# A change to a kernel

A Trainium2 kernel in raw Bass. Each change is traced through the code before it is run; then its result is given, and at the end why.

## The inputs

From the reference program:

~~~python
kernel_name = 'mk_conv_attn_hybrid_d2_conv_nchw128_r4_a0959e'
~~~

The reference program's inputs, by name, type and shape:

~~~text
x: float32 [32, 32, 16, 25]
L0_conv_A_learned: float32 [25, 25]
L0_conv_A_flat: float32 [25, 25]
L0_conv_A_intra: float32 [25, 25]
L0_conv_A_inter: float32 [25, 25]
L0_conv_Wgc: float32 [32, 32]
L0_conv_bn_gc: float32 [4, 32]
L0_conv_Wb1: float32 [8, 32]
L0_conv_bn_b1: float32 [4, 8]
L0_conv_Wt1: float32 [8, 8, 5]
L0_conv_bn_t1: float32 [4, 8]
L0_conv_Wb2: float32 [8, 32]
L0_conv_bn_b2: float32 [4, 8]
L0_conv_Wt2: float32 [8, 8, 5]
L0_conv_bn_t2: float32 [4, 8]
L0_conv_Wb3: float32 [8, 32]
L0_conv_bn_b3: float32 [4, 8]
L0_conv_bn_p3: float32 [4, 8]
L0_conv_Wb4: float32 [8, 32]
L0_conv_bn_b4: float32 [4, 8]
L1_attn_rotation_params: float32 [1024]
L1_attn_entangle_params: float32 [1024]
L1_attn_Wq: float32 [32, 32]
L1_attn_Wk: float32 [32, 32]
L1_attn_Wv: float32 [32, 32]
L1_ffn_W: float32 [32, 32]
L1_ffn_V: float32 [32, 32]
L1_ffn_gamma: float32 [32]
L1_ffn_beta: float32 [32]
~~~

## The kernel

This version passes the check below. Parts that the changes do not touch are left out, as marked.

~~~python
from contextlib import ExitStack
import numpy as np
import concourse.bass as bass
from concourse import mybir
F32 = mybir.dt.float32
BF16 = mybir.dt.bfloat16
I32 = mybir.dt.int32
ALU = mybir.AluOpType
ACT = mybir.ActivationFunctionType
B, C, T, V = 32, 32, 16, 25
N = T * V
NB = 4
G = B // NB
PAIRS = G // 2
P = NB * C
BR, CB, K = 4, C // 4, 5
CH = C // 2
TT, MT = 4, 100
OUTER = (-2, -1, 1, 2)
PAD = 4 * V
EPS = 1e-5
L = 10
NC = N // L
BLOCKS = ((0, 1), (1, 4), (4, 7), (7, 10))
COLS = G * NC
HALF = COLS // 2
FULL = N // P
TAIL = N - FULL * P
TILES = NB * FULL + 1
UNITS = (TILES + 1) // 2
ADDS = NB * (FULL - 1)
PROB = TILES * N
RB = 8
TWO_ONES = float(np.frombuffer(np.uint32(0x3F803F80).tobytes(), np.float32)[0])
ARENA = 12600
MEET = (2.0 ** -18) ** 2
COLUMNS = {}
def _place(at, *entries):
    for name, width in entries:
        COLUMNS[name] = (at, width)
        at += width
    return at
LATE_W = _place(0, ("center", P), ("mean", P), ("wT", P), ("w", P), ("vT", P), ("avg4", P), ("tail_ones", P),
                ("mix", P), ("branch", P), ("taps", 2 * P), ("middle", P), ("rotT", P), ("wqT", P), ("entT", P),
                ("wkT", P), ("wvT", P), ("sel", C))
ALL_W = _place(LATE_W, ("al", MT), ("alT", MT), ("intraT", MT), ("interT", MT), ("flatT", MT), ("ident", P),
               ("bn_g", 3), ("bn_b", 3), ("bn_m", 3), ("bn_v", 3), ("keep", 3), ("pass", 3), ("not_first", 1),
               ("third", 1), ("gamma", 1), ("beta", 1), ("eps", 1), ("ones", C))
def build(nc, x_tok, x, consts, out):
    with ExitStack() as ctx:
        def sb(name, shape, dt=F32):
            return ctx.enter_context(nc.sbuf_tensor(name, shape, dt))
        def sem(name):
            return ctx.enter_context(nc.semaphore(name))
        cst = sb("cst", [P, ALL_W])
        def c_(name, rows=P):
            o, w = COLUMNS[name]
            return cst[0:rows, o:o + w]
        t0 = sb("t0", [P, G, N])
        vst = sb("vst", [P, G, P * FULL + C])
        ka, kb, qa, qb = ([sb(f"{name}{h}", [P, NB, N], BF16) for h in range(2)] for name in ("ka", "kb", "qa", "qb"))
        ul = sb("ul", [P, 2, L, G // 2, NC])
        yb = sb("yb", [P, L + 1, G, NC])
        ys, yd = (sb(name, [P, G, NC])[:, :, :] for name in ("ys", "yd"))
        outs = sb("outs", [P, G, N])
        arena = sb("arena", [P, ARENA])
        vb = sb("vb", [P, 2, 4 * P])
        prep = sb("prep", [P, 2 * P + 5 * MT])
        small = sb("small", [P, 64])
# ... lines 70 to 72 left out
        ps = ctx.enter_context(nc.psum_tensor("ps", [P, 8, 512], F32))
# ... lines 74 to 78 left out
        def piece(width, dt=F32):
            a = arena[:, cut[0]:cut[0] + width]
            cut[0] += width
            return a if dt == F32 else a.bitcast(dt)
        xks = piece(2 * TT * P).rearrange("p (g n) -> p g n", g=2)
        xk = [xks[:, h, :] for h in range(2)]
# ... lines 85 to 88 left out
        mx, ts = y0, y4
        at_1 = max(cut[0], PROB)
        cut[0] = at_1
        rstd = [piece(N) for _ in range(2)]
# ... lines 93 to 99 left out
        sqk, sqq = sq, rstd
        assert max(cut[0], at_1 + PROB + N) <= ARENA
        prob = [arena[:, o:o + PROB].rearrange("p (k n) -> p k n", k=TILES) for o in (0, at_1)]
        rden = arena[:, at_1 + PROB:at_1 + PROB + N]
# ... lines 104 to 106 left out
        dka, dqa, dkb, dqb = (nc.dram_tensor(name, [G, P, n * N], BF16, kind="Internal").ap()
                              for name, n in (("dka", 4), ("dqa", 4), ("dkb", 2), ("dqb", 2)))
        de = nc.dram_tensor("de", [PAIRS, P, N], BF16, kind="Internal").ap()
        def col(n, w=1, rows=P):
            return small[0:rows, n:n + w]
        rowsum, dmax, dln, dcol = (col(n, 1, MT) for n in range(4))
        bn_ln, bn_r, bn_s, bn_ms, bn_h = (col(4 + 3 * n, 3) for n in range(5))
        bn_s2, bn_h2 = col(19, 3), col(22, 3)
        mv, tot, nvar, lnv, rsv, scl, nshf, okc = (
            col(25, 2), col(27, 2), *(col(n) for n in range(29, 35)))
        S_GC, S_Z, S_POST = 0, 1, 2
        K_AT, Q_AT = (0, 1, 2), (1, 2, 0)
        early_in, late_in, x_tok_in, x_in, one_rows, e_stored, out_done = (
            sem(n) for n in ("early_in", "late_in", "x_tok_in", "x_in", "one_rows",
                             "e_stored", "out_done"))
        kq_stored = [sem("kq_stored0"), sem("kq_stored1")]
        operands_in = [sem("operands_in0"), sem("operands_in1")]
        zeroed, abs_done, dve_c, act_c, pe_c, mlo_ready, prep_done = (
            sem(n) for n in ("zeroed", "abs_done", "dve_c", "act_c", "pe_c", "mlo_ready", "prep_done"))
        (v_mixed, y0_ready, mixed, y_ready, branched, zp_ready, mx_ready, u_ready, u_act, pooled, tapped, ts_ready,
         t0_ready) = (
            sem(n) for n in ("v_mixed", "y0_ready", "mixed", "y_ready", "branched", "zp_ready", "mx_ready",
                             "u_ready", "u_act", "pooled", "tapped", "ts_ready", "t0_ready"))
        (centered, sq_ready, var_done, ln_ready, rstd_ready, xl_ready, kq_done, k1_ready, q1_ready, rk_ready,
         rq_ready, seconds, parts_ready, v_done, v_ready, e_done, es_ready, e_step, e_ready) = (
            sem(n) for n in ("centered", "sq_ready", "var_done", "ln_ready", "rstd_ready", "xl_ready", "kq_done",
                             "k1_ready", "q1_ready", "rk_ready", "rq_ready", "seconds", "parts_ready", "v_done",
                             "v_ready", "e_done", "es_ready", "e_step", "e_ready"))
        (s_done, e1_done, p_ready, part_sum, psum_used, sums_done, vb_ready, pv_done, rden_ready, nrm_ready,
         t1_ready) = (
            sem(n) for n in ("s_done", "e1_done", "p_ready", "part_sum", "psum_used", "sums_done", "vb_ready",
                             "pv_done", "rden_ready", "nrm_ready", "t1_ready"))
        wc_done, wc_ready, centered2, sq2_ready, var2_done, ln2_ready, rs2_ready, wx_done, u2_ready, stat_ready = (
            sem(n) for n in ("wc_done", "wc_ready", "centered2", "sq2_ready", "var2_done", "ln2_ready", "rs2_ready",
                             "wx_done", "u2_ready", "stat_ready"))
        bn_c, bn_pe, bn_act, primed, cmp_c, cmp_pe, flag_ok, added = (
            sem(n) for n in ("bn_c", "bn_pe", "bn_act", "primed", "cmp_c", "cmp_pe", "flag_ok", "added"))
        start_ok = [sem("start_ok0"), sem("start_ok1")]
        seeded = [sem("seeded0"), sem("seeded1")]
        pre = [sem("pre0"), sem("pre1")]
        y_ok = [sem("y_ok0"), sem("y_ok1")]
        CREDIT = 2
        CREDIT1 = 1
        CREDIT_DMA = 16
        OUT_G = 2
        SLOT = HALF
        PRIMED = 3 * SLOT
        PRIME_ORDER = (3, 7, 0, 4, 1, 5, 6, 2)
        LAST_STEP_ADDS = L + 1
        def by_step(t, s):
            return t[:, :, :].rearrange("p g (c s) -> p s (g c)", s=L)[:, bass.ds(s, 1), :].rearrange("p o n -> p (o n)")
        NORM_BANKS = (6, 7)
        LAST_BANKS = {G - 2: (0, 1), G - 1: (2, 3)}
        def step_slot(h, s):
            bank, o = (3, 0) if s == 0 else ((s - 1) // 3, SLOT * ((s - 1) % 3))
            return ps[:, 4 * h + bank, o:o + SLOT]
        def block_of(s):
            return next(n for n, (lo, hi) in enumerate(BLOCKS) if lo <= s < hi)
        def y_half(h, s):
            return yb[:, s, 4 * h:4 * h + 4, :].rearrange("p g c -> p (g c)")
        def apart(eng):
            eng.wait_ge(early_in, 16)
        def tiles(u):
            return 2 * u, min(2 * u + 2, TILES)
        def slot(par, u):
            return (par * UNITS + u) % 2
        ACT_TAPS = (2, 3)
        def tap_input(par, j, k):
            o = PAD + V * OUTER[k] * (j + 1)
            return tap_in[par][j][C * k:C * k + C, :], zp[par][C * j:C * j + C, o:o + N]
        def at(t, g):
            return t[:, bass.ds(g, 1), :].rearrange("p o n -> p (o n)")
        block = ctx.enter_context(nc.Block())
        @block.sync
        def _(sp):
            sp.dma_start(cst[:, LATE_W:], consts[:, LATE_W:]).then_inc(early_in, 16)
            def load_tokens(i):
                sp.dma_start(xks[0:MT], x_tok[2 * i:2 * i + 2].rearrange("g p n -> p g n")).then_inc(x_tok_in, 16)
            def store(i):
                for par in range(2):
                    g = 2 * i + par
                    sp.wait_ge(parts_ready, 2 * g + 2)
                    kpp, qpp = kp[par], qp[par]
                    for scratch, lo, hi, part in (
                            (dka, 0, 2, kpp[:, 0:1].to_broadcast([P, 2, N])),
                            (dka, 2, 4, kpp[:, 1:2].to_broadcast([P, 2, N])),
                            (dqa, 0, 2, qpp[:, 1:3]), (dqa, 2, 4, qpp[:, 1:3]),
                            (dkb, 0, 2, kpp[:, 0:3:2]),
                            (dqb, 0, 2, qpp[:, 0:2])):
                        sp.dma_start(scratch[bass.ds(g, 1), :, N * lo:N * hi].rearrange("o p (s n) -> (o p) s n", n=N),
                                     part).then_inc(kq_stored[par], 16)
                sp.wait_ge(e_ready, i + 1 + CREDIT1)
                sp.dma_start(de[bass.ds(i, 1)].rearrange("o p n -> p (o n)"), ep[:, 2, :]).then_inc(e_stored, 16)
            def load_operands(i, par):
                g = 2 * i + par
                sp.wait_ge(kq_stored[par], 96 * i + 96 + CREDIT_DMA)
                sp.wait_ge(e_stored, 16 * i + 16 + CREDIT_DMA)
                for dst, scratch, n in ((ka, dka, 4), (qa, dqa, 4), (kb, dkb, 2), (qb, dqb, 2)):
                    sp.dma_start(dst[par][0:n * C, :, :], scratch[bass.ds(g, 1)].rearrange(
                        "o (b c) (s n) -> (c s) (o b) n", b=NB, n=N)).then_inc(operands_in[par], 16)
                rows = de[bass.ds(i, 1)].rearrange("o (g h b r) n -> g h r (o b) n", g=2, h=2, b=NB)
                for h, (dst, row) in enumerate(((kb, 2 * C), (qb, 2 * C + 3))):
                    sp.dma_start(dst[par][row:row + 3, :, :], rows[par, h, 0:3]).then_inc(operands_in[par], 16)
# ... lines 210 to 230 left out
            def store_output(sums):
                for h in range(2):
                    sp.wait_ge(added, LAST_STEP_ADDS * (sums - 1) + L + h)
                    for g in range(4 * h, 4 * h + 4, OUT_G):
                        sp.dma_start(out[g:g + OUT_G].rearrange("g p n -> p g n"),
                                     outs[:, g:g + OUT_G, :]).then_inc(out_done, 16)
                sp.wait_ge(out_done, 16 * (G // OUT_G) * sums)
# ... lines 238 to 242 left out
        def _(pool):
            fills = [(zp[h][:, o:o + PAD], 0.0) for h in range(2) for o in (0, PAD + N)]
            fills += [(t[h][64:96, :, :].rearrange("p b n -> p (b n)").bitcast(F32), v)
                      for t, v in ((kb, 0.0), (qb, TWO_ONES)) for h in range(2)]
            for n, (t, v) in enumerate(fills):
                if n:
                    pool.wait_ge(zeroed, n)
                nc.gpsimd.memset(t, v).then_inc(zeroed, 1)
            pool.wait_ge(zeroed, len(fills))
            pool.wait_ge(early_in, 16)
            def square_parts(i):
                a, b, f = (ep[:, s, :] for s in range(3))
                pool.wait_ge(es_ready, 2 * i + 2 + CREDIT)
                pool.wait_ge(e_stored, 16 * i + CREDIT_DMA)
                nc.gpsimd.tensor_tensor(a, es, c_("not_first").to_broadcast([P, N]), ALU.mult).then_inc(e_step, 1)
                pool.wait_ge(e_step, 3 * i + 1)
                nc.gpsimd.tensor_tensor(es, es, a, ALU.add).then_inc(e_step, 1)
                pool.wait_ge(e_step, 3 * i + 2)
                nc.gpsimd.tensor_tensor(b, es, c_("third").to_broadcast([P, N]), ALU.mult).then_inc(e_step, 1)
                pool.wait_ge(e_step, 3 * i + 3)
                nc.gpsimd.tensor_tensor(f, es, b, ALU.add).then_inc(e_ready, 1)
            def values(g, par):
                nc.gpsimd.tensor_copy(vb[:, par, 0:P * FULL],
                                      vst[:, bass.ds(g, 1), 0:P * FULL].rearrange("p o n -> p (o n)"))
                nc.gpsimd.tensor_tensor(
                    vb[:, par, P * FULL:].rearrange("p (b c) -> p b c", b=NB),
                    vst[:, bass.ds(g, 1), P * FULL:].to_broadcast([P, NB, C]),
                    c_("tail_ones").rearrange("p (b c) -> p b c", b=NB), ALU.mult).then_inc(vb_ready, 1)
            square_parts(0)
            for par in range(2):
                values(par, par)
            with pool.Fori(1, PAIRS) as i:
                square_parts(i)
            with pool.Fori(0, PAIRS - 1) as i:
                for par in range(2):
                    pool.wait_ge(pv_done, 2 * i + par + 1)
                    apart(pool)
                    values(2 * i + 2 + par, par)
        @block.scalar
        def _(act):
# ... lines 283 to 294 left out
            def y_relu(i):
                for par in range(2):
                    act.wait_ge(mixed, 2 * i + par + 1)
                    nc.scalar.activation(y4[par], ps[:, 2 * par + 1, 0:N], ACT.Relu, bias=bn_h2[:, S_GC:S_GC + 1],
                                         scale=bn_s2[:, S_GC:S_GC + 1]).then_inc(y_ready, 1)
            def branches(i):
                for par in range(2):
                    act.wait_ge(branched, 2 * i + par + 1)
                    for lo, hi, f in ((0, 96, ACT.Relu), (96, P, ACT.Identity)):
                        last = nc.scalar.activation(zp[par][lo:hi, PAD:PAD + N], ps[lo:hi, 2 * par, 0:N], f,
                                                    bias=bn_h2[lo:hi, S_Z:S_Z + 1], scale=bn_s2[lo:hi, S_Z:S_Z + 1])
                    last.then_inc(zp_ready, 1)
                for par in range(2):
                    act.wait_ge(zp_ready, 2 * i + par + 1)
                    for k in ACT_TAPS:
                        last = nc.scalar.copy(*tap_input(par, 1, k))
                    last.then_inc(u_act, 1)
            def t_relu(i):
                for par in range(2):
                    g = 2 * i + par
                    act.wait_ge(ts_ready, g + 1)
                    nc.scalar.activation(at(t0, g), ts[par], ACT.Relu,
                                         bias=bn_h2[:, S_POST:S_POST + 1]).then_inc(t0_ready, 1)
            def squares(i):
                for par in range(2):
                    act.wait_ge(centered, 2 * i + par + 1)
                    nc.scalar.activation(sq[par], ps[:, 4 + 2 * par, 0:N], ACT.Square).then_inc(sq_ready, 1)
            def inverse_roots(i):
                for par in range(2):
                    act.wait_ge(var_done, 2 * i + par + 1)
                    nc.scalar.activation(rstd[par], ps[:, 5 + 2 * par, 0:N], ACT.Ln,
                                         bias=c_("eps")).then_inc(ln_ready, 1)
                for par in range(2):
                    act.wait_ge(ln_ready, 2 * i + par + 1)
                    nc.scalar.activation(rstd[par], rstd[par], ACT.Exp, scale=-0.5).then_inc(rstd_ready, 1)
            def kq_firsts(i):
                for par in range(2):
                    g = 2 * i + par
                    act.wait_ge(kq_done, g + 1)
                    act.wait_ge(kq_stored[par], 96 * i + CREDIT_DMA)
                    for parts, slot, s, n, ready in ((kp, K_AT[0], sqk, 4, k1_ready), (qp, Q_AT[0], sqq, 5, q1_ready)):
                        nc.scalar.copy(parts[par][:, slot, :], ps[:, n + 2 * par, 0:N])
                        nc.scalar.activation(s[par], ps[:, n + 2 * par, 0:N], ACT.Square).then_inc(ready, 1)
            def v_and_squares(i):
                for par in range(2):
                    g = 2 * i + par
                    act.wait_ge(v_done, g + 1)
                    nc.scalar.copy(at(vst, g), ps[:, 4 + 2 * par, 0:P * FULL + C]).then_inc(v_ready, 1)
                    act.wait_ge(e_done, g + 1)
                    act.wait_ge(e_ready, i + 1)
                    lo, hi = 2 * C * par, 2 * C * (par + 1)
                    nc.scalar.copy(es[lo:hi], ps[lo:hi, 5 + 2 * par, 0:N]).then_inc(es_ready, 1)
            y_relu(0)
            branches(0)
# ... lines 349 to 357 left out
            def inner(g, par, u):
                act.wait_ge(s_done, UNITS * g + u + 1)
                lo, hi = tiles(u)
                o = 2 * slot(par, u)
                nc.scalar.activation(prob[par][:, lo:hi, :], ps[:, o:o + hi - lo, 0:N], ACT.Exp,
                                     scale=2.0).then_inc(e1_done, 1)
            def outer(g, par, u):
                act.wait_ge(e1_done, UNITS * g + u + 1)
                lo, hi = tiles(u)
                p = prob[par][:, lo:hi, :]
                nc.scalar.activation(p, p, ACT.Exp).then_inc(p_ready, 1)
            def norm2(g, step, banks=NORM_BANKS):
                if step == 0:
                    act.wait_ge(centered2, g + 1)
                    nc.scalar.activation(sq2, ps[:, banks[0], 0:N], ACT.Square).then_inc(sq2_ready, 1)
                elif step == 1:
                    act.wait_ge(var2_done, g + 1)
                    if g > 0:
                        act.wait_ge(u2_ready, g)
                    nc.scalar.activation(rs2, ps[:, banks[0], 0:N], ACT.Ln, bias=c_("eps")).then_inc(ln2_ready, 1)
                else:
                    act.wait_ge(ln2_ready, g + 1)
                    nc.scalar.activation(rs2, rs2, ACT.Exp, scale=-0.5).then_inc(rs2_ready, 1)
            def weights(g, par):
                since = g if isinstance(g, int) else G
                if since > 1:
                    act.wait_ge(pv_done, g - 1)
                for u in range(UNITS):
                    if since == 1 and u == 2:
                        for h in range(2):
                            act.wait_ge(kq_stored[h], 96 * PAIRS + CREDIT_DMA)
                    inner(g, par, u)
                    if u:
                        outer(g, par, u - 1)
                    elif since > 0:
                        outer(g - 1, 1 - par, UNITS - 1)
                    if u in (0, 1) and since > 2:
                        norm2(g - 3, u + 1)
                    if u == 4 and since > 1:
                        norm2(g - 2, 0)
            for step, first, end in ((squares, 0, 2), (inverse_roots, 2, 3), (kq_firsts, 3, 5),
                                     (v_and_squares, 5, UNITS)):
                step(PAIRS - 1)
                for u in range(first, end):
                    inner(0, 0, u)
                    if u:
                        outer(0, 0, u - 1)
            for g in range(1, G):
                weights(g, g % 2)
            outer(G - 1, 1, UNITS - 1)
            for step in range(1, 3):
                norm2(G - 3, step)
            for g in (G - 2, G - 1):
                for step in range(3):
                    norm2(g, step, LAST_BANKS[g])
            act.wait_ge(bn_c, 3)
            nc.scalar.activation(lnv, nvar, ACT.Ln, bias=c_("eps"), scale=-1.0).then_inc(bn_act, 1)
            act.wait_ge(bn_act, 1)
            nc.scalar.activation(rsv, lnv, ACT.Exp, scale=-0.5).then_inc(bn_act, 1)
            nc.scalar.preload_act_table_set("sigmoid_and_others")
            def step(h, s):
                nc.scalar.activation(y_half(h, s + 1), step_slot(h, s), ACT.Sigmoid).then_inc(y_ok[h], 1)
            def steps(base):
                for s in range(L):
                    for h in range(2):
                        act.wait_ge(pre[h], base + s)
                        step(h, s)
            for h in range(2):
                act.wait_ge(seeded[h], 1)
                step(h, 0)
            for s in range(1, L):
                for h in range(2):
                    act.wait_ge(pre[h], s)
                    step(h, s)
            act.wait_ge(cmp_c, 1)
            steps(L)
            act.wait_ge(flag_ok, 1)
            with act.If(act.value_load(flag[0:1, 0:1], min_val=0, max_val=1) != 0):
                with act.Fori(0, NC - 1) as k:
                    steps(2 * L + L * k)
        @block.vector
        def _(dve):
            count = [0]
            def link(ins, s=dve_c, c=count):
                c[0] += 1
                ins.then_inc(s, 1)
                dve.wait_ge(s, c[0])
            dve.wait_ge(early_in, 16)
            dve.wait_ge(abs_done, 1)
            link(nc.vector.tensor_scalar(dmax, rowsum, 1e-6, None, ALU.max))
            dve.wait_ge(act_c, 4)
            link(nc.vector.tensor_scalar(dd, c_("ident", MT)[:, 0:MT], dcol, None, ALU.mult))
            dve.wait_ge(pe_c, 1)
            link(nc.vector.scalar_tensor_tensor(out=ia, in0=ps[0:MT, 2, 0:MT], scalar=dcol,
                                                in1=c_("ident", MT)[:, 0:MT], op0=ALU.mult, op1=ALU.add))
            dve.wait_ge(pe_c, 3)
            nc.vector.tensor_copy(mlo[:, 0, :], ps[0:MT, 2, 0:MT])
            link(nc.vector.tensor_copy(t2, ps[0:MT, 3, 0:MT]))
            dve.wait_ge(pe_c, 4)
            nc.vector.tensor_copy(mlo[:, 1, :], ps[0:MT, 0, 0:MT]).then_inc(mlo_ready, 1)
            link(nc.vector.tensor_tensor(bn_s, bn_r, c_("bn_g"), ALU.mult))
            link(nc.vector.tensor_tensor(bn_ms, bn_s, c_("bn_m"), ALU.mult))
            link(nc.vector.tensor_tensor(bn_h, c_("bn_b"), bn_ms, ALU.subtract))
            link(nc.vector.tensor_tensor(bn_h2, bn_h, c_("keep"), ALU.mult))
            link(nc.vector.tensor_tensor(bn_s, bn_s, c_("keep"), ALU.mult))
            link(nc.vector.tensor_tensor(bn_s2, bn_s, c_("pass"), ALU.add))
            dve.wait_ge(pe_c, 6)
            nc.vector.tensor_copy(aq[:, 0, :], ps[:, 6, 0:P])
            nc.vector.tensor_copy(aq[:, 1, :], ps[:, 7, 0:P]).then_inc(prep_done, 1)
            dve.wait_ge(zeroed, 4)
            def y_copy(i):
                for par in range(2):
                    dve.wait_ge(v_mixed, 2 * i + par + 1)
                    nc.vector.tensor_copy(y0[par], ps[:, 2 * par, 0:N]).then_inc(y0_ready, 1)
            def tap_inputs(i):
                for par in range(2):
                    g = 2 * i + par
                    z = zp[par]
                    dve.wait_ge(zp_ready, g + 1)
                    nc.vector.tensor_tensor(mx[par][64:96, :], z[64:96, PAD - V:PAD - V + N],
                                            z[64:96, PAD + V:PAD + V + N], ALU.max).then_inc(mx_ready, 1)
                    for j in range(2):
                        for k in range(len(OUTER)):
                            if j == 0 or k not in ACT_TAPS:
                                last = nc.vector.tensor_copy(*tap_input(par, j, k))
                        last.then_inc(u_ready, 1)
                    dve.wait_ge(mx_ready, g + 1)
                    mid = z[64:96, PAD:PAD + N]
                    nc.vector.tensor_tensor(mid, mid, mx[par][64:96, :], ALU.max).then_inc(pooled, 1)
            def add_x(i):
                for par in range(2):
                    dve.wait_ge(tapped, 2 * i + par + 1)
                    nc.vector.scalar_tensor_tensor(out=ts[par], in0=ps[:, 2 * par + 1, 0:N],
                                                   scalar=bn_s2[:, S_POST:S_POST + 1], in1=at(t0, 2 * i + par),
                                                   op0=ALU.mult, op1=ALU.add).then_inc(ts_ready, 1)
            def norm(i):
                for par in range(2):
                    g = 2 * i + par
                    dve.wait_ge(rstd_ready, g + 1)
                    nc.vector.tensor_tensor(xl[par], ps[:, 4 + 2 * par, 0:N], rstd[par],
                                            ALU.mult).then_inc(xl_ready, 1)
            def rests(i):
                for par in range(2):
                    g = 2 * i + par
                    dve.wait_ge(k1_ready, g + 1)
                    nc.vector.tensor_tensor(rk[par], ps[:, 4 + 2 * par, 0:N], kp[par][:, K_AT[0], :],
                                            ALU.subtract).then_inc(rk_ready, 1)
                    dve.wait_ge(q1_ready, g + 1)
                    nc.vector.tensor_tensor(rq[par], ps[:, 5 + 2 * par, 0:N], qp[par][:, Q_AT[0], :],
                                            ALU.subtract).then_inc(rq_ready, 1)
            def parts(i):
                for par in range(2):
                    g = 2 * i + par
                    for n, (r, p, slots) in enumerate(((rk, kp, K_AT), (rq, qp, Q_AT))):
                        dve.wait_ge((rk_ready, rq_ready)[n], g + 1)
                        nc.vector.tensor_copy(p[par][:, slots[1], :], r[par]).then_inc(seconds, 1)
                    for n, (r, p, slots) in enumerate(((rk, kp, K_AT), (rq, qp, Q_AT))):
                        dve.wait_ge(seconds, 2 * g + n + 1)
                        nc.vector.tensor_tensor(p[par][:, slots[2], :], r[par], p[par][:, slots[1], :],
                                                ALU.subtract).then_inc(parts_ready, 1)
# ... lines 518 to 533 left out
            def add_tiles(g, par, u):
                dve.wait_ge(p_ready, UNITS * g + u + 1)
                for t in range(*tiles(u)):
# ... lines 537 to 540 left out
                    if k == 1:
                        a = prob[par][:, t - 1, :]
                    else:
                        a = dst
                        dve.wait_ge(part_sum, ADDS * g + (FULL - 1) * b + k - 1)
                    nc.vector.tensor_tensor(dst, a, prob[par][:, t, :], ALU.add).then_inc(part_sum, 1)
            def reciprocals(g, first=False):
                dve.wait_ge(sums_done, g + 1)
                if first:
                    for h in range(2):
                        dve.wait_ge(kq_stored[h], 96 * PAIRS + CREDIT_DMA)
                else:
                    dve.wait_ge(nrm_ready, g)
                nc.vector.reciprocal(rden, ps[:, 5, 0:N]).then_inc(rden_ready, 1)
            def quotient(g, first=False):
                dve.wait_ge(pv_done, g + 1)
                dve.wait_ge(rden_ready, g + 1)
                if not first:
                    dve.wait_ge(t1_ready, g)
                nc.vector.tensor_tensor(nrm, ps[:, 4, 0:N], rden, ALU.mult).then_inc(nrm_ready, 1)
            def residual(g):
                dve.wait_ge(nrm_ready, g + 1)
                nc.vector.tensor_tensor(at(t0, g), at(t0, g), nrm, ALU.add).then_inc(t1_ready, 1)
            def project2(g, banks=NORM_BANKS):
                dve.wait_ge(wx_done, g + 1)
                dve.wait_ge(rs2_ready, g + 1)
                nc.vector.tensor_tensor(ul[:, g // 4, :, g % 4, :],
                                        ps[:, banks[1], 0:N].rearrange("p (c s) -> p s c", s=L),
                                        rs2.rearrange("p (c s) -> p s c", s=L), ALU.mult).then_inc(u2_ready, 1)
            def stats(g):
                dve.wait_ge(u2_ready, g + 1)
                nc.vector.bn_stats(stat[:, g, :], ul[:, g // 4, :, g % 4, :]).then_inc(stat_ready, 1)
            def attend(g, par):
                since = g if isinstance(g, int) else G
                if since > 1:
                    dve.wait_ge(psum_used, g - 1)
                for u in range(UNITS - 1):
                    add_tiles(g, par, u)
                    if since > 2 and u == 0:
                        project2(g - 3)
                    if since > 0 and u == 2:
                        reciprocals(g - 1, first=since == 1)
                    if since > 2 and u == 2:
                        stats(g - 3)
                    if since > 0 and u == 4:
                        quotient(g - 1, first=since == 1)
                        residual(g - 1)
            for g in range(G):
                attend(g, g % 2)
            project2(G - 3)
            stats(G - 3)
            reciprocals(G - 1)
            project2(G - 2, LAST_BANKS[G - 2])
            quotient(G - 1)
            residual(G - 1)
            stats(G - 2)
            project2(G - 1, LAST_BANKS[G - 1])
            stats(G - 1)
            bc = [0]
            def blink(ins):
                link(ins, bn_c, bc)
            dve.wait_ge(stat_ready, G)
            blink(nc.vector.bn_aggr(mv, stat[:, :, :].rearrange("p g s -> p (g s)")))
            blink(nc.vector.scalar_tensor_tensor(out=mv[:, 1:2], in0=mv[:, 0:1], scalar=mv[:, 0:1], in1=mv[:, 1:2],
                                                 op0=ALU.mult, op1=ALU.add))
            nc.vector.memset(yb[:, 0, :, :], 0.0)
            dve.wait_ge(bn_pe, 1)
            nc.vector.tensor_copy(tot, ps[:, 2, 0:2]).then_inc(bn_pe, 1)
            dve.wait_ge(bn_pe, 2)
            blink(nc.vector.scalar_tensor_tensor(out=nvar, in0=tot[:, 0:1], scalar=tot[:, 0:1], in1=tot[:, 1:2],
                                                 op0=ALU.mult, op1=ALU.subtract))
            dve.wait_ge(bn_act, 2)
            blink(nc.vector.tensor_tensor(scl, rsv, c_("gamma"), ALU.mult))
            blink(nc.vector.scalar_tensor_tensor(out=nshf, in0=tot[:, 0:1], scalar=scl, in1=c_("beta"),
                                                 op0=ALU.mult, op1=ALU.subtract))
            def seed(h, n):
                lo, hi = BLOCKS[n]
                bank = 4 * h + (3, 0, 1, 2)[n]
                nc.vector.tensor_scalar(ps[:, bank, 0:SLOT * (hi - lo)],
                                        ul[:, h, lo:hi, :, :].rearrange("p s g c -> p (s g c)"),
                                        scl, nshf, ALU.mult, ALU.subtract).then_inc(seeded[h], 1)
            def chain(h, base):
                dve.wait_ge(y_ok[h], base)
                nc.vector.tensor_copy(yb[:, 0, 4 * h:4 * h + 4, 1:NC],
                                      yb[:, L, 4 * h:4 * h + 4, 0:NC - 1]).then_inc(start_ok[h], 1)
            for n in range(len(BLOCKS)):
                for h in range(2):
                    dve.wait_ge(primed, 1 + PRIME_ORDER.index(4 * h + (3, 0, 1, 2)[n]))
                    seed(h, n)
            for n in range(len(BLOCKS) - 1):
                for h in range(2):
                    dve.wait_ge(y_ok[h], BLOCKS[n][1])
                    seed(h, n)
            for h in range(2):
                chain(h, L)
            nc.vector.tensor_copy(ys, yb[:, L, :, :]).then_inc(cmp_c, 1)
            for h in range(2):
                seed(h, len(BLOCKS) - 1)
            def add_residual(base):
                for j in range(L - 1):
                    for h in range(2):
                        dve.wait_ge(y_ok[h], base + j + 1)
                    nc.vector.tensor_tensor(by_step(outs, j), by_step(t0, j),
                                            yb[:, j + 1, :, :].rearrange("p g c -> p (g c)"),
                                            ALU.add).then_inc(added, 1)
                for h in range(2):
                    dve.wait_ge(y_ok[h], base + L)
                    nc.vector.tensor_tensor(by_step(outs[:, 4 * h:4 * h + 4, :], L - 1),
                                            by_step(t0[:, 4 * h:4 * h + 4, :], L - 1),
                                            y_half(h, L), ALU.add).then_inc(added, 1)
            add_residual(L)
            dve.wait_ge(cmp_c, 1)
            nc.vector.tensor_tensor(yd, yb[:, L, :, :], ys, ALU.subtract).then_inc(cmp_c, 1)
            dve.wait_ge(cmp_c, 2)
            nc.vector.tensor_tensor(ys, yd, yd, ALU.mult).then_inc(cmp_c, 1)
            dve.wait_ge(cmp_c, 3)
            nc.vector.tensor_scalar(yd, ys, MEET, None, ALU.is_le, ALU.add, accum_out=okc).then_inc(cmp_c, 1)
            dve.wait_ge(cmp_pe, 1)
            nc.vector.tensor_scalar(flag[0:1, 0:1], ps[0:1, 7, 0:1], float(P * COLS), None,
                                    ALU.not_equal).then_inc(flag_ok, 1)
            dve.wait_ge(flag_ok, 1)
            with dve.If(dve.value_load(flag[0:1, 0:1], min_val=0, max_val=1) != 0):
                dve.wait_ge(primed, len(PRIME_ORDER) + 1)
                with dve.Fori(0, NC - 1) as k:
                    for h in range(2):
                        chain(h, 2 * L + L * k)
                        for n in range(len(BLOCKS)):
                            seed(h, n)
                for h in range(2):
                    dve.wait_ge(y_ok[h], 2 * L + L * (NC - 1))
                dve.wait_ge(out_done, 16 * (G // OUT_G))
                add_residual(2 * L + L * (NC - 2))
        @block.tensor
        def _(pe):
            mm_ = nc.tensor.matmul
            for s in (v_ready, es_ready):
                pe.sem_inc(s, CREDIT)
            pe.sem_inc(e_ready, CREDIT1)
            pe.wait_ge(dve_c, 2)
            mm_(ps[0:MT, 2, 0:MT], t2, dd, start=True, stop=True).then_inc(pe_c, 1)
            pe.wait_ge(dve_c, 3)
            mm_(ps[0:MT, 2, 0:MT], c_("intraT", MT), ia, start=True, stop=True).then_inc(pe_c, 1)
            mm_(ps[0:MT, 3, 0:MT], c_("interT", MT), ia, start=True, stop=True).then_inc(pe_c, 1)
            pe.wait_ge(dve_c, 4)
            mm_(ps[0:MT, 0, 0:MT], c_("flatT", MT), t2, start=True, stop=True).then_inc(pe_c, 1)
            pe.wait_ge(late_in, 16)
            mm_(ps[:, 6, 0:P], c_("rotT"), c_("wqT"), start=True, stop=True).then_inc(pe_c, 1)
            mm_(ps[:, 7, 0:P], c_("entT"), c_("wkT"), start=True, stop=True).then_inc(pe_c, 1)
            pe.wait_ge(mlo_ready, 1)
            def mix_v(i):
                pe.wait_ge(x_tok_in, 16 * i + 16)
                for par in range(2):
                    if not isinstance(i, int):
                        pe.wait_ge(zp_ready, 2 * i + par - 1)
                    for tt in range(TT):
                        for h in range(2):
                            o = P * tt + NB * CH * h
                            last = mm_(ps[NB * CH * h:NB * CH * (h + 1), 2 * par, MT * tt:MT * tt + MT],
                                       xk[par][0:MT, o:o + NB * CH], mlo[:, h, :], start=True, stop=True,
                                       skip_group_check=True)
                    last.then_inc(v_mixed, 1)
            def mix_c(i):
                for par in range(2):
                    pe.wait_ge(y0_ready, 2 * i + par + 1)
                    if not isinstance(i, int):
                        pe.wait_ge(ts_ready, 2 * i + par - 1)
                    mm_(ps[:, 2 * par + 1, 0:N], c_("mix"), y0[par], start=True, stop=True).then_inc(mixed, 1)
            def branches(i):
                for par in range(2):
                    pe.wait_ge(y_ready, 2 * i + par + 1)
                    mm_(ps[:, 2 * par, 0:N], c_("branch"), y4[par], start=True, stop=True).then_inc(branched, 1)
            def taps(i):
                for par in range(2):
                    o = COLUMNS["taps"][0]
                    for j in range(2):
                        pe.wait_ge(u_ready, 2 * (2 * i + par) + j + 1)
                        if j:
                            pe.wait_ge(u_act, 2 * i + par + 1)
                        mm_(ps[:, 2 * par + 1, 0:N], cst[:, o + P * j:o + P * j + P], tap_in[par][j],
                            start=(j == 0), stop=False)
                    pe.wait_ge(pooled, 2 * i + par + 1)
                    mm_(ps[:, 2 * par + 1, 0:N], c_("middle"), zp[par][:, PAD:PAD + N],
                        start=False, stop=True).then_inc(tapped, 1)
            def center(i):
                for par in range(2):
                    g = 2 * i + par
                    pe.wait_ge(t0_ready, g + 1)
                    pe.wait_ge(v_ready, g + 1)
                    mm_(ps[:, 4 + 2 * par, 0:N], c_("center"), at(t0, g), start=True, stop=True).then_inc(centered, 1)
            def variance(i):
                for par in range(2):
                    g = 2 * i + par
                    pe.wait_ge(sq_ready, g + 1)
                    pe.wait_ge(es_ready, g + 1)
                    mm_(ps[:, 5 + 2 * par, 0:N], c_("mean"), sq[par], start=True, stop=True).then_inc(var_done, 1)
            def project_kq(i):
                for par in range(2):
                    pe.wait_ge(xl_ready, 2 * i + par + 1)
                    mm_(ps[:, 4 + 2 * par, 0:N], aq[:, 1, :], xl[par], start=True, stop=True)
                    mm_(ps[:, 5 + 2 * par, 0:N], aq[:, 0, :], xl[par], start=True, stop=True).then_inc(kq_done, 1)
# ... lines 741 to 772 left out
            def scores(g, par, u):
                if u >= 2 or not isinstance(g, int) or g > 0:
                    pe.wait_ge(e1_done, UNITS * g + u - 1)
                for t in range(*tiles(u)):
                    bank = 2 * slot(par, u) + t % 2
                    if t < TILES - 1:
                        blocks = [(0, t // FULL, P * (t % FULL), P)]
                    else:
                        blocks = [(C * b, b, N - C, C) for b in range(NB)]
                    for row, b, o, keys in blocks:
                        for kk, qq, rows, first in ((ka, qa, P, True), (kb, qb, 96, False)):
                            last = mm_(ps[row:row + keys, bank, 0:N],
                                       kk[par][0:rows, b, o:o + keys], qq[par][0:rows, b, :],
                                       start=first, stop=not first, skip_group_check=True)
                last.then_inc(s_done, 1)
            def sums(g, par, first):
                pe.wait_ge(part_sum, ADDS * (g + 1))
                if not first:
                    pe.wait_ge(rden_ready, g)
                for b in range(NB):
                    last = mm_(ps[C * b:C * b + C, 5, 0:N], c_("ones"), psum[:, par, b, :], start=True, stop=False,
                               skip_group_check=True)
                last.then_inc(psum_used, 1)
            def tail_sums(g, par):
                pe.wait_ge(p_ready, UNITS * (g + 1))
                mm_(ps[:, 5, 0:N], c_("tail_ones"), prob[par][:, TILES - 1, :], start=False, stop=True,
                    skip_group_check=True).then_inc(sums_done, 1)
            def products(g, par, k, first):
                if k == 0:
                    pe.wait_ge(vb_ready, g + 1)
                    if not first:
                        pe.wait_ge(nrm_ready, g)
                pe.wait_ge(p_ready, UNITS * g + (TILES - 1 - FULL + k) // 2 + 1)
                if k == FULL:
                    mm_(ps[:, 4, 0:N], vb[:, par, P * k:P * k + P], prob[par][:, TILES - 1, :], start=False, stop=True,
                        skip_group_check=True).then_inc(pv_done, 1)
                    return
                for b in range(NB):
                    mm_(ps[C * b:C * b + C, 4, 0:N], vb[:, par, P * k + C * b:P * k + C * b + C],
                        prob[par][:, FULL * b + k, :], start=(k == 0), stop=False, skip_group_check=True)
            def center2(g, banks=NORM_BANKS):
                pe.wait_ge(t1_ready, g + 1)
                if banks == NORM_BANKS:
                    pe.wait_ge(ln2_ready, g)
                else:
                    pe.wait_ge(e1_done, UNITS * G - 1)
                mm_(ps[:, banks[0], 0:N], c_("center"), t0[:, g, :], start=True, stop=True).then_inc(centered2, 1)
            def project2(g, banks=NORM_BANKS):
                pe.wait_ge(wc_ready, 1)
                if banks == NORM_BANKS:
                    pe.wait_ge(u2_ready, g)
                mm_(ps[:, banks[1], 0:N], wc[:, :], t0[:, g, :], start=True, stop=True).then_inc(wx_done, 1)
            def variance2(g, banks=NORM_BANKS):
                pe.wait_ge(sq2_ready, g + 1)
                mm_(ps[:, banks[0], 0:N], c_("mean"), sq2, start=True, stop=True).then_inc(var2_done, 1)
            PRODUCTS_AT = (1, 2, 4, 5)
            def attend(g, par):
                since = g if isinstance(g, int) else G
                for u in range(UNITS):
                    scores(g, par, u)
                    if since > 0 and u in PRODUCTS_AT:
                        products(g - 1, 1 - par, PRODUCTS_AT.index(u), first=since == 1)
                    if since > 0 and u == 3:
                        sums(g - 1, 1 - par, first=since == 1)
                        tail_sums(g - 1, 1 - par)
                    if since > 1 and u == 4:
                        center2(g - 2)
                    if since > 1 and u == 5:
                        project2(g - 2)
                    if since > 1 and u == 6:
                        variance2(g - 2)
            pe.wait_ge(operands_in[0], 96)
            for step, first, end in ((center, 0, 2), (variance, 2, 3), (project_kq, 3, 5), (project_v, 5, UNITS)):
                step(PAIRS - 1)
                for u in range(first, end):
                    scores(0, 0, u)
            pe.wait_ge(v_ready, G + CREDIT)
            pe.wait_ge(es_ready, G + CREDIT)
            for g in range(1, G):
                pe.wait_ge(operands_in[g % 2], 96 * (g // 2 + 1))
                attend(g, g % 2)
            products(G - 1, 1, 0, False)
            center2(G - 2, LAST_BANKS[G - 2])
            project2(G - 2, LAST_BANKS[G - 2])
            sums(G - 1, 1, False)
            tail_sums(G - 1, 1)
            variance2(G - 2, LAST_BANKS[G - 2])
            for k in range(1, FULL + 1):
                products(G - 1, 1, k, False)
            center2(G - 1, LAST_BANKS[G - 1])
            variance2(G - 1, LAST_BANKS[G - 1])
            project2(G - 1, LAST_BANKS[G - 1])
            def prime(bank):
                mm_(ps[:, bank, 0:PRIMED], ka[0][:, 0, 0:P], ka[0][:, 0:2, :].rearrange("p b n -> p (b n)")[:, 0:PRIMED],
                    start=True, stop=True).then_inc(primed, 1)
            pe.wait_ge(bn_c, 2)
            mm_(ps[:, 2, 0:2], c_("avg4"), mv, start=True, stop=True).then_inc(bn_pe, 1)
            pe.wait_ge(nrm_ready, G)
            for bank in PRIME_ORDER[:-1]:
                prime(bank)
            pe.wait_ge(bn_pe, 2)
            prime(PRIME_ORDER[-1])
            def step(h, s):
                mm_(step_slot(h, s), c_("vT"), y_half(h, s), start=False, stop=True,
                    skip_group_check=True).then_inc(pre[h], 1)
            def steps(sweep):
                for s in range(L):
                    for h in range(2):
                        pe.wait_ge(seeded[h], len(BLOCKS) * sweep + block_of(s) + 1)
                        if s == 0:
                            pe.wait_ge(start_ok[h], sweep)
                        else:
                            pe.wait_ge(y_ok[h], L * sweep + s)
                        step(h, s)
            for s in range(1, L):
                for h in range(2):
                    pe.wait_ge(seeded[h], block_of(s) + 1)
                    pe.wait_ge(y_ok[h], s)
                    step(h, s)
            steps(1)
            pe.wait_ge(cmp_c, 4)
            mm_(ps[0:1, 7, 0:1], okc, c_("ones")[:, 0:1], start=True, stop=True).then_inc(cmp_pe, 1)
            pe.wait_ge(flag_ok, 1)
            with pe.If(pe.value_load(flag[0:1, 0:1], min_val=0, max_val=1) != 0):
                prime(7)
                with pe.Fori(0, NC - 1) as k:
                    steps(k + 2)
def _blocks(a, n):
    r, c = a.shape
    m = np.zeros((n * r, n * c), a.dtype)
    for k in range(n):
        m[k * r:k * r + r, k * c:k * c + c] = a
    return m
def _constants(i):
    f = np.float32
    m = np.zeros((P, ALL_W), f)
    def put(name, a):
        o, w = COLUMNS[name]
        a = np.asarray(a)
        assert a.shape[1] == w, name
        m[0:a.shape[0], o:o + w] = a
    put("ident", np.eye(P, dtype=f))
    for name, a in (("al", i["L0_conv_A_learned"]), ("alT", i["L0_conv_A_learned"].T), ("intraT", i["L0_conv_A_intra"].T),
                    ("interT", i["L0_conv_A_inter"].T), ("flatT", i["L0_conv_A_flat"].T)):
        put(name, _blocks(a, TT))
    bn = np.ones((4, P, 3), f)
    bn[:, :, 0] = np.tile(i["L0_conv_bn_gc"], (1, NB))
    for j, name in enumerate(("bn_b1", "bn_b2", "bn_b3", "bn_b4")):
        bn[:, C * j:C * j + C, 1] = np.tile(i["L0_conv_" + name], (1, NB))
    for b in range(NB):
        for j, name in enumerate(("bn_t1", "bn_t2", "bn_p3")):
            bn[:, C * b + CB * j:C * b + CB * j + CB, 2] = i["L0_conv_" + name]
    for k, name in enumerate(("bn_g", "bn_b", "bn_m", "bn_v")):
        put(name, bn[k])
    keep = np.ones((P, 3), f)
    keep[np.arange(P) % C >= 3 * CB, 2] = 0
    put("keep", keep)
    put("pass", 1 - keep)
    r = np.arange(P)[:, None] % RB
    put("not_first", np.where(np.isin(r, (1, 2)), -1, 0).astype(f))
    put("third", np.where(r == 2, -1, 0).astype(f))
    put("gamma", np.tile(i["L1_ffn_gamma"], NB)[:, None])
    put("beta", np.tile(i["L1_ffn_beta"], NB)[:, None])
# ... lines 936 to 940 left out
    branch = np.zeros((P, BR, NB, CB), f)
    taps = np.zeros((len(OUTER), NB, CB, 2, NB, BR, CB), f)
    middle = np.zeros((BR, NB, CB, NB, BR, CB), f)
    for b in range(NB):
# ... lines 945 to 970 left out
    put("avg4", np.tile(np.eye(C, dtype=f) / NB, (NB, NB)))
    return m
def kernel(**inputs):
    import concourse.bacc as bacc
# ... lines 975 to 981 left out
    args = [nc.dram_tensor(k, a.shape, F32, kind="ExternalInput").ap() for k, a in arrays.items()]
    out = nc.dram_tensor("out", (G, P, N), F32, kind="ExternalOutput").ap()
    build(nc, *args, out)
    got = run_bass_kernel_spmd(nc, [arrays], core_ids=[0]).results[0]["out"]
    return got.reshape(B, C, T, V)
~~~

## The check

Each version is built for the chip and then run in the instruction-level simulator with its race detector on. The run must end, and the outputs must be finite and agree with the reference within bounds. A version can fail by a data race, a semaphore race, a deadlock, NaN or inf, wrong values, a read of memory that it has not written, or a refusal by the build. The simulator fills memory that was never written with NaN and refuses most reads of bytes that still belong to an earlier tile. The race detector takes semaphore waits and drains, with what follows from them, as order. Queue order serves between TensorE's matmuls and transposes, except in the row-tile case below; on another engine it does not order a compute instruction's write after an earlier compute instruction's read, whatever the distance. It also counts as data races, when nothing orders them, two engines on one PSUM bank and 32-partition quadrant, reads included; two matmuls from different row tiles of one tiling mode into one bank and quadrant; and two Pool instructions in which different Q7 cores both read or both write the same 16 partitions, the cores being counted from each operand's start partition. A wait on an engine's compute instruction covers its earlier compute instructions. Most reads of SBUF or PSUM bytes last written under another tensor's name are refused, padding included.

## Change 1, to the kernel above

~~~diff
--- before.py
+++ after.py
@@ -21,7 +21,8 @@
 EPS = 1e-5
 L = 10
 NC = N // L
-BLOCKS = ((0, 1), (1, 4), (4, 7), (7, 10))
+BLOCKS = ((0, 1), (1, 2), (2, 5), (5, 8), (8, 10))
+SKIP = 1
 COLS = G * NC
 HALF = COLS // 2
 FULL = N // P
@@ -158,8 +159,11 @@
         NORM_BANKS = (6, 7)
         LAST_BANKS = {G - 2: (0, 1), G - 1: (2, 3)}
         def step_slot(h, s):
-            bank, o = (3, 0) if s == 0 else ((s - 1) // 3, SLOT * ((s - 1) % 3))
+            bank, o = (3, SLOT * s) if s < 2 else ((s - 2) // 3, SLOT * ((s - 2) % 3))
             return ps[:, 4 * h + bank, o:o + SLOT]
+        def step_slots(h, lo, hi):
+            bank, o = (3, SLOT * lo) if lo < 2 else ((lo - 2) // 3, 0)
+            return ps[:, 4 * h + bank, o:o + SLOT * (hi - lo)]
         def block_of(s):
             return next(n for n, (lo, hi) in enumerate(BLOCKS) if lo <= s < hi)
         def y_half(h, s):
@@ -424,17 +428,17 @@
                         step(h, s)
             for h in range(2):
                 act.wait_ge(seeded[h], 1)
-                step(h, 0)
-            for s in range(1, L):
+                step(h, SKIP)
+            for s in range(SKIP + 1, L):
                 for h in range(2):
-                    act.wait_ge(pre[h], s)
+                    act.wait_ge(pre[h], s - SKIP)
                     step(h, s)
             act.wait_ge(cmp_c, 1)
-            steps(L)
+            steps(L - SKIP)
             act.wait_ge(flag_ok, 1)
             with act.If(act.value_load(flag[0:1, 0:1], min_val=0, max_val=1) != 0):
                 with act.Fori(0, NC - 1) as k:
-                    steps(2 * L + L * k)
+                    steps(2 * L - SKIP + L * k)
         @block.vector
         def _(dve):
             count = [0]
@@ -615,24 +619,25 @@
                                                  op0=ALU.mult, op1=ALU.subtract))
             def seed(h, n):
                 lo, hi = BLOCKS[n]
-                bank = 4 * h + (3, 0, 1, 2)[n]
-                nc.vector.tensor_scalar(ps[:, bank, 0:SLOT * (hi - lo)],
+                nc.vector.tensor_scalar(step_slots(h, lo, hi),
                                         ul[:, h, lo:hi, :, :].rearrange("p s g c -> p (s g c)"),
                                         scl, nshf, ALU.mult, ALU.subtract).then_inc(seeded[h], 1)
             def chain(h, base):
                 dve.wait_ge(y_ok[h], base)
                 nc.vector.tensor_copy(yb[:, 0, 4 * h:4 * h + 4, 1:NC],
                                       yb[:, L, 4 * h:4 * h + 4, 0:NC - 1]).then_inc(start_ok[h], 1)
-            for n in range(len(BLOCKS)):
+            for n in range(1, len(BLOCKS)):
                 for h in range(2):
-                    dve.wait_ge(primed, 1 + PRIME_ORDER.index(4 * h + (3, 0, 1, 2)[n]))
-                    seed(h, n)
-            for n in range(len(BLOCKS) - 1):
-                for h in range(2):
-                    dve.wait_ge(y_ok[h], BLOCKS[n][1])
+                    dve.wait_ge(primed, 1 + PRIME_ORDER.index(4 * h + (3, 0, 1, 2)[n - 1]))
                     seed(h, n)
             for h in range(2):
-                chain(h, L)
+                seed(h, 0)
+            for n in range(1, len(BLOCKS) - 1):
+                for h in range(2):
+                    dve.wait_ge(y_ok[h], BLOCKS[n][1] - SKIP)
+                    seed(h, n)
+            for h in range(2):
+                chain(h, L - SKIP)
             nc.vector.tensor_copy(ys, yb[:, L, :, :]).then_inc(cmp_c, 1)
             for h in range(2):
                 seed(h, len(BLOCKS) - 1)
@@ -648,7 +653,7 @@
                     nc.vector.tensor_tensor(by_step(outs[:, 4 * h:4 * h + 4, :], L - 1),
                                             by_step(t0[:, 4 * h:4 * h + 4, :], L - 1),
                                             y_half(h, L), ALU.add).then_inc(added, 1)
-            add_residual(L)
+            add_residual(L - SKIP)
             dve.wait_ge(cmp_c, 1)
             nc.vector.tensor_tensor(yd, yb[:, L, :, :], ys, ALU.subtract).then_inc(cmp_c, 1)
             dve.wait_ge(cmp_c, 2)
@@ -663,13 +668,13 @@
                 dve.wait_ge(primed, len(PRIME_ORDER) + 1)
                 with dve.Fori(0, NC - 1) as k:
                     for h in range(2):
-                        chain(h, 2 * L + L * k)
+                        chain(h, 2 * L - SKIP + L * k)
                         for n in range(len(BLOCKS)):
                             seed(h, n)
                 for h in range(2):
-                    dve.wait_ge(y_ok[h], 2 * L + L * (NC - 1))
+                    dve.wait_ge(y_ok[h], 2 * L - SKIP + L * (NC - 1))
                 dve.wait_ge(out_done, 16 * (G // OUT_G))
-                add_residual(2 * L + L * (NC - 2))
+                add_residual(2 * L - SKIP + L * (NC - 2))
         @block.tensor
         def _(pe):
             mm_ = nc.tensor.matmul
@@ -878,16 +883,16 @@
             def steps(sweep):
                 for s in range(L):
                     for h in range(2):
-                        pe.wait_ge(seeded[h], len(BLOCKS) * sweep + block_of(s) + 1)
+                        pe.wait_ge(seeded[h], len(BLOCKS) * sweep + block_of(s))
                         if s == 0:
                             pe.wait_ge(start_ok[h], sweep)
                         else:
-                            pe.wait_ge(y_ok[h], L * sweep + s)
+                            pe.wait_ge(y_ok[h], L * sweep - SKIP + s)
                         step(h, s)
-            for s in range(1, L):
+            for s in range(SKIP + 1, L):
                 for h in range(2):
-                    pe.wait_ge(seeded[h], block_of(s) + 1)
-                    pe.wait_ge(y_ok[h], s)
+                    pe.wait_ge(seeded[h], block_of(s))
+                    pe.wait_ge(y_ok[h], s - SKIP)
                     step(h, s)
             steps(1)
             pe.wait_ge(cmp_c, 4)
~~~

### Trace

1. Hunks in order.
- `BLOCKS` becomes five blocks (0,1),(1,2),(2,5),(5,8),(8,10); `SKIP = 1`.
- `step_slot`: steps 0,1 go to bank 4h+3 at columns 0 and SLOT; steps 2..9 go to banks 4h+0..2. New `step_slots`.
- ACT: the first sweep starts at step 1; `pre` bases drop by 1.
- DVE: `seed` uses `step_slots`; seeding order changes; `y_ok` bases in `chain` and `add_residual` drop by 1.
- PE: `seeded` waits lose the `+ 1`; the first sweep starts at s=2; `y_ok` waits drop by 1.

2. Geometry. N=400, NC=40, G=8, COLS=320, SLOT=160, PRIMED=480. Slots, relative to bank 4h:
- s=0: bank 3, 0:160. s=1: bank 3, 160:320.
- s=2,3,4: bank 0 at 0, 160, 320. s=5,6,7: bank 1. s=8,9: bank 2 at 0, 160.
- `step_slots`: block 0 is bank 3, 0:160; block 1 is bank 3, 160:320; block 2 is bank 0, 0:480; block 3 is bank 1, 0:480; block 4 is bank 2, 0:320.

All lie inside 512 columns and inside the primed 480, and the widths match the `ul` slices. Steps 0 and 1 now share one bank: 3 for h=0, 7 for h=1. In the old layout that bank held step 0 alone.

3. DVE seed order per half, with the value of `seeded[h]` after each.
- First loop: block 1→1, block 2→2, block 3→3, block 4→4. The `primed` waits name banks 3,0,1,2 at index n-1, which are the banks written.
- `seed(h, 0)`→5, with no wait of its own.
- Then block 1→6 after `y_ok>=1`, block 2→7 after `y_ok>=4`, block 3→8 after `y_ok>=7`.
- `chain(h, 9)`, the `ys` copy, then block 4→9.

4. PE, first sweep. For s=2 it waits `seeded>=block_of(2)=2` and `y_ok>=1`; s=5 waits 3 and 4; s=9 waits 4 and 8. Each value is the right seed. `pre[h]` counts s=2→1 up to s=9→8. ACT waits `pre>=s-1`, which matches. `y_ok[h]` counts step 1→1 up to step 9→9.

5. PE, `steps(1)`. `seeded>=5+block_of(s)`: s=0→5 (block 0), s=1→6, s=2→7, s=5→8, s=8→9. All match step 3. `y_ok>=9+s`: ACT's second-sweep step s-1 brings `y_ok` to 9+s. `pre` after s is 9+s, and ACT's `steps(9)` waits 9+s. The chain advances: `start_ok` needs `y_ok>=9`, reached in the first sweep; `cmp_c>=1` follows. No cycle appears.

6. Is ACT's first read ordered against the new `seed(h, 0)`? The ACT lines are:
`act.wait_ge(seeded[h], 1)` then `step(h, SKIP)`, which reads `step_slot(h, 1)` = `ps[:, 4h+3, 160:320]` on all 128 partitions.
That read is ordered after the block 1 seed, so the data is right. The DVE lines after the first loop are:
`for h in range(2): seed(h, 0)`, which writes `ps[:, 4h+3, 0:160]` on all 128 partitions.

Which waits has DVE passed before that write? In the changed section only `primed`: values 1,2,3,4,5,6,8,7 for banks 3,7,0,4,1,5,2,6. Those increments come from PE's `prime`, which waits on `bn_c`, `nrm_ready` and `bn_pe`; none of these follows ACT's sigmoid. Earlier, DVE waited `bn_act>=2`, which covers ACT only up to the `rsv` Exp, before the sigmoid. The first `dve.wait_ge(y_ok[h], ...)` stands in the loop after `seed(h, 0)`. In the other direction, ACT waits for `seeded>=1` only, not 5.

So the ACT read of bank 3 and the DVE write of bank 3 have no order in either direction; the same holds for bank 7. The columns are disjoint, but the Trainium skill, "PSUM — Partial Sum Buffer", states that two engines on one bank and quadrant collide even at disjoint columns, and the detector counts that pairing as a data race.

7. What wait did the old code have here? The old reseed loop began at n=0 with `dve.wait_ge(y_ok[h], BLOCKS[0][1])`, value 1, before `seed(h, 0)` touched bank 4h+3 a second time. The change moved that seed out of the loop, and the wait did not move with it. The byte-level need vanished, since the columns differ; the bank-level need remained.

8. Does distance help? Between the block 1 seed for h=0 and `seed(0, 0)` lie seven DVE seeds of up to 480 columns, so in time ACT may well finish first, unless `preload_act_table_set` delays it. Between two engines the detector takes only waits and drains, with what follows from them, as order, so the pair stays unordered whatever the timing.

9. Other accesses to bank 4h+3.
- The block 1 reseed waits `y_ok>=1`, after ACT's step 1 read; closed.
- PE s=0 of sweep 1 waits `start_ok>=1` from `chain`, a later DVE instruction than seeds 5 to 8, so it covers them.
- ACT s=0 waits `pre>=9`. PE s=1 waits `y_ok>=10`, after that read. ACT s=1 waits `pre>=10`. These alternate strictly.

10. Reseeds of the other banks. Block 2 in bank 0 waits `y_ok>=4`, ACT step 4, the last reader, itself after PE s=4. Block 3 waits 7, step 7. Block 4 follows `chain`'s `y_ok>=9`, step 9. Each reseed comes after its bank's last use in the first sweep.

11. Accumulation bits. `prime` sets bits on 0:480 with `start=True`; DVE seeds leave them alone and the steps use `start=False`, so slot 160:320 of bank 3 accumulates onto its seed. The flag matmul clears bank 7's bits in quadrant 0, and `prime(7)` restores them in the fallback.

12. `yb` reads. In the first sweep, ACT step 1 writes `yb[:, 2]` and PE s=2 reads it. `yb[:, 1]` is unwritten in that sweep and unread: PE s=1 reads it only from sweep 1 on, after `y_ok>=10`. `add_residual(9)` waits 9+j+1: j=0→10 for `yb[:, 1]`, j=8→18 for `yb[:, 9]`, last 19 for `yb[:, 10]`. Correct values. `yb[:, 0]` column 0 comes from the unchanged memset.

13. Fallback loop, k=0. PE waits `seeded>=10+block`; DVE stands at 9 and seeds blocks 0..4 as 10..14. `chain(h, 19)` precedes them. ACT base 19 matches `pre` after s=0 of sweep 2. Here PE s=0 writes bank 4h+3 after `seeded>=10` while DVE's next seed, value 11, writes the same bank: a second unordered pair, met only if `flag` is nonzero. The final wait 19+390=409 equals 9+10+390.

14. Values. The warm-up sweep has nine steps instead of ten, so the chained start is slightly less converged; `MEET` sends a mismatch to the fallback. The weights are set in left-out lines of `_constants`, so whether the branch is taken cannot be read off.

15. Weighing. Counts, shapes and banks are consistent, so no deadlock, refusal or unwritten read is forecast. The pair in step 6, ACT's sigmoid read against DVE's `seed(h, 0)` in banks 3 and 7, lies on the unconditional path and lacks order on every schedule. The fallback conflict of step 13 is later and conditional. The expected first failure is a PSUM bank conflict reported as a data race.

Verdict before the run: it fails with a data race (chance of passing: 5 in 100).

### Result

The version failed with a data race.

~~~text
PsumBankConflict: PSUM bank conflict (core 0): Activation READ(ps) and the earlier DVE WRITE(ps) both use PSUM bank 3, partitions 0-31, and nothing orders them: the earlier instruction is DVE instruction #271 and engine Activation is only synchronized with DVE instructions through #263.
Prior Instruction I-1489 : DVE TensorScalarPtr out=[dt.float32@ps_set+1536:[[4096, 128], [1, 160]]] in=[dt.float32@ul_set:[[3200, 128], [1, 160]], dt.float32@small_set+32:[[64, 128], [1, 1]], dt.float32@small_set+33:[[64, 128], [1, 1]]] op0=AluOpType.mult reverse0=False op1=AluOpType.subtract reverse1=False apply_transpose=False is_tensor_scalar_addr=False is_scalar_tensor_tensor=False is_tensor_tensor_scan=False negate_second_output=False  update:S[seeded0]++1
Current Instruction I-843 : ACT Activation wait:S[seeded0]>=1 out=[dt.float32@yb_set+640:[[3520, 128], [1, 160]]] in=[dt.float32@ps_set+1696:[[4096, 128], [1, 160]], 0, 1, 0] func=ActivationFunctionType.Sigmoid  update:S[y_ok0]++1
~~~

## Trying a fix

Step 6 found it: DVE #271 (I-1489) is `seed(0, 0)` at +1536; ACT I-843 reads step 1 at +1696, bank 3, synchronized only through #263, the block 1 seed. `seed(h, 0)` needs step 7's lost wait. Step 13's fallback pair is the same slip, so PE step 0 must await block 1.

~~~diff
--- before.py
+++ after.py
@@ -632,4 +632,5 @@
                     seed(h, n)
             for h in range(2):
+                dve.wait_ge(y_ok[h], 1)
                 seed(h, 0)
             for n in range(1, len(BLOCKS) - 1):
@@ -884,5 +885,5 @@
                 for s in range(L):
                     for h in range(2):
-                        pe.wait_ge(seeded[h], len(BLOCKS) * sweep + block_of(s))
+                        pe.wait_ge(seeded[h], len(BLOCKS) * sweep + max(block_of(s), 1))
                         if s == 0:
                             pe.wait_ge(start_ok[h], sweep)
~~~

`y_ok[h]` reaches 1 after ACT's step 1 read, which needs only `seeded[h]` at 1, so the new wait closes both banks without a cycle. PE step 0 now waits for 6 in sweep 1, already behind `start_ok`, and for 11 in sweep 2, which DVE reaches unaided. No count moves. The remaining risk is a fault hidden in the later sweeps or in the values after the shorter warm-up. Chance of passing: 90 in 100.

The patched version passed the check.

The pass confirms the first edit: `dve.wait_ge(y_ok[h], 1)` orders `seed(h, 0)` after ACT's read in both banks. It does not prove the `max(block_of(s), 1)` edit alone, since the output does not show whether the fallback ran; the patched version was not run on a chip. The patch cures the fault and gives up the overlap of the block 0 seed with ACT's step 1. An ACT wait for `seeded[h]` at 5 could also order that pair.

## Why change 1 failed

The deciding rule is in the check and in the Trainium skill, "PSUM — Partial Sum Buffer": two engines may not use one bank and quadrant at once, even at disjoint columns. The original kernel reseeded the bank of step 0 only after `dve.wait_ge(y_ok[h], BLOCKS[n][1])`, and no other step used that bank.

A chip would be harmed when the two overlap: that page reports an error status and wrong reads, while a write that collides only with a read landed intact (not run).

The trace in hindsight. Steps 6 and 7 decided it: the first named the pair, the second the lost wait. The seven seeds of step 8 match the ids #263 and #271. Its guess that ACT may finish first in time did not hold in the failing run, where the DVE write is the earlier one. That run stopped before the flag was computed. The patched version's pass shows that the counts of steps 3 to 5 can run to the end, but not which way the branch of steps 13 and 14 went. Step 14 rested on left-out lines of `_constants` and said so.

To carry over. When a change packs two slots into one PSUM bank, or moves a PSUM write out of a loop that carried a wait, list every other engine's access to that bank and quadrant, not only to those columns, and find the wait that orders each pair.
